# A change to a kernel

A Trainium2 kernel in raw Bass. Each change is traced through the code before it is run; then its result is given, and at the end why.

## The inputs

The reference program's inputs, by name, type and shape:

~~~text
x: float32 [2, 512, 128]
ctx_768: float32 [2, 32, 96]
L0_attn_W_attn: float32 [128, 384]
L0_attn_b_attn: float32 [384]
L0_attn_W_proj: float32 [128, 128]
L0_attn_b_proj: float32 [128]
L0_xattn_Wq: float32 [128, 1024]
L0_xattn_Wk: float32 [96, 1024]
L0_xattn_Wv: float32 [96, 1024]
L0_xattn_Wo: float32 [1024, 128]
L0_xattn_bo: float32 [128]
L0_ffn_router_w: float32 [8, 128]
L0_ffn_gate_w: float32 [8, 352, 128]
L0_ffn_up_w: float32 [8, 352, 128]
L0_ffn_down_w: float32 [8, 128, 352]
~~~

## The kernel

This version passes the check below. Parts that the changes do not touch are left out, as marked.

~~~python
from contextlib import ExitStack
import concourse.bass as bass
from concourse import mybir
F32 = mybir.dt.float32
BF16 = mybir.dt.bfloat16
I32 = mybir.dt.int32
ALU = mybir.AluOpType
ACT = mybir.ActivationFunctionType
AX = mybir.AxisListType
P = 128
B, T, D = 2, 512, 128
QT = T // P
NT = B * QT
H, DH = 16, 8
GH = 4
NG = B * H // GH
GPB = H // GH
SC = 9 * DH
MP = 2
SA = SC + MP
VW = 32
CT, CW = 32, 96
XH, XD = 16, 64
XC = XH * XD // P
XS = XH * CT
E, I = 8, 352
IC = 3
IR = I - 2 * P
PW = 2 * D + 1
RR = 32
STRIPS = P // RR
NU = (NT * P + E * (RR - 1)) // RR
NS = -(-NU // STRIPS)
READS = ((0, 1), (1, 3), (3, 6), (6, NS))
FILLS = 5
WARM_AGAIN = 3
WARM_LATER = 20
WARM = 12
YB = 4
EPS = 1e-5
LN3_LAG = 4
TA = 5
ROUND = float(1 << 23)
UNITS = 12
KU = 2 * QT
CONST_W = 3 * P + NS * STRIPS + E + NT
def max_units():
    units = []
    for qt in reversed(range(QT)):
        heads = {3: 1, 2: 1, 1: 2, 0: 2}[qt]
        units += [(qt, j, heads) for j in range(0, GH, heads)]
    return units
def decoder_layer(nc, x, ctx_t, w_attn, b_attn_qk, b_attn_v, w_proj, b_proj, wq_t, wk, wv, wo, bo,
                  router_t, gate_up, down, consts, out):
    units = max_units()
    assert len(units) == UNITS
    with ExitStack() as ctx:
        def sb(name, shape, dt=F32):
            return ctx.enter_context(nc.sbuf_tensor(name, shape, dt))
        def sem(name):
            return ctx.enter_context(nc.semaphore(name))
        q_parts_dram = nc.dram_tensor("q_parts_dram", (B, 3, DH, H, T), BF16, kind="Internal").ap()
        k_parts_dram = nc.dram_tensor("k_parts_dram", (B, 5, DH, H, T), BF16, kind="Internal").ap()
        routed_dram = nc.dram_tensor("routed_dram", (NS * P, PW), F32, kind="Internal").ap()
        cst = sb("cst", [P, CONST_W])
        ident = cst[:, 0:P]
        o0 = 3 * P
        unit_index = cst[:, o0:o0 + NS * STRIPS]
# ... lines 69 to 88 left out
        xn_t = sb("xn_t", [P, B, T])
        stat = sb("stat", [P, 3, NT, 6])
        mv = sb("mv", [P, 3, NT, 2])
        var_eps = sb("var_eps", [P, 2, NT])
# ... lines 93 to 129 left out
        a_sb = sb("a_sb", [P, B, XS])
        bm_sb = sb("bm_sb", [P, B, 4, D])
        attn_t = xn[:, 0:QT, :].rearrange("p t d -> p (t d)")
        xn2 = xn[:, QT:NT, :]
        xn2_t = xn_t
        xn3_t = sb("xn3_t", [P, P])
        x1 = sb("x1", [P, NT, D])
        xm = sb("xm", [P, 2, XH])
        xe = sb("xe", [P, 2, XS])
        xp = sb("xp", [P, 2, XS])
        xs_sum = sb("xs_sum", [P, 2, XH])
        xp_t = sb("xp_t", [P, 2, XS])
        row = sb("row", [P, NT, PW])
        xn3, x2 = row[:, :, 0:D], row[:, :, D:2 * D]
        row_token = row[:, :, 2 * D].bitcast(I32)
        logit_max = sb("logit_max", [P, NT])
# ... lines 146 to 153 left out
        shift = sb("shift", [P, E])
        beyond = sb("beyond", [P, NT - TA, E])
        slot_e = sb("slot_e", [P, NT, E])
        slot_f = sb("slot_f", [P, NT])
# ... lines 158 to 162 left out
        empty_row = sb("empty_row", [P, PW])
        routed_t = sb("routed_t", [P, 2, P])
        act_gate = sb("act_gate", [P, 2, I])
        hidden = sb("hidden", [P, 2, I])
        warm = sb("warm", [P, T], BF16)
        warm_act = sb("warm_act", [P, 1])
        ps = ctx.enter_context(nc.psum_tensor("ps", [P, 8, T], F32))
        names = """x0_in x1_in warm_ready ln1_sums w_attn_in bias_in const_in ctx_in wkv_in wqo_in proj_in xbias_in
            router_in experts_in const_ready ones_ready dve_chain pool_chain ln1_stats rstd1
            xn_ready xn_tr xn_t_ready qk_mm v_mm v_ready full_ready hi_ready rest_ready mid_ready
            low_ready parts_out0 parts_out1 stack0_first stack0_in stack1_first stack1_in ones_in
            kt_mm kt_read vt_mm vt_read kv_blk_zero a_mm a_read bm_mm bm_read unit_ready unit_read
            mparts_ready m_tr m_t_ready m_rows_even m_rows_odd st_ready exp_done masked pv_done
            o_copied o_tr attn_ready attn_tr attn_t_ready x1_mm x1_ready ln2_stats xn2_ready xn2_tr
            xn2_t_ready xs_mm ln2_sums ln3_sums xmax_ready xsum_ready xsub_ready xexp_done
            xinv_ready xp_ready xp_tr xp_t_ready x2_mm x2_ready ln3_stats xn3_ready xn3_tr
            xn3_t_ready logits_mm chosen_ready counts_mm slot_ready experts_known zero_ready
            zero_out scattered routed_in0 routed_in1 routed_in2 routed_in3 routed_tr routed_t_ready
            gate_mm up_mm silu_done hidden_ready hidden_tr hidden_t_ready y_mm y_ready out_done0
            out_done1 out_done2 out_done3 units_counted beyond_found old_slots beyond_chosen
            shift_known units_placed unit_batch_known bm_ready rstd2 rstd3 vg_ready xb_ready
            gate_up_copied down_copied last_down_copied""".split()
        s = {n: sem(n) for n in names}
        block = ctx.enter_context(nc.Block())
        def bank(n):
            return ps[:, n, :]
        def logits(lo, hi):
            return bank(5 if lo < TA else 1)[:, lo * E:hi * E]
        S_BANK = (0, 1)
        ST_BANK = (2, 4)
        O_BANK = 6
        MISC = 7
        PREP_BANK = (0, 6)
        def tile_offsets(engine, which, n, most):
            registers = [engine.alloc_register(f"offset{which}_{n}_{j}") for j in range(STRIPS)]
            engine.load(registers, unit_expert[0:1, which, STRIPS * n:STRIPS * (n + 1)])
            return [engine.snap(reg, donate=True, min_val=0, max_val=most) for reg in registers]
        @block.sync
        def _(sp):
            sp.dma_start(x_sb[:, 0:QT, :], x[0].rearrange("(t p) d -> p t d", p=P)).then_inc(s["x0_in"], 16)
            sp.dma_start(cst[:], consts).then_inc(s["const_in"], 16)
            sp.dma_start(w_attn_sb[:], w_attn).then_inc(s["w_attn_in"], 16)
            sp.dma_start(x_sb[:, QT:NT, :], x[1].rearrange("(t p) d -> p t d", p=P)).then_inc(s["x1_in"], 16)
            sp.dma_start(ctx_sb[:], ctx_t).then_inc(s["ctx_in"], 16)
            sp.dma_start(wk_sb, wk).then_inc(s["wkv_in"], 16)
            sp.dma_start(wv_sb, wv).then_inc(s["wkv_in"], 16)
            sp.dma_start(wq_sb, wq_t.rearrange("(c p) d -> p c d", p=P)).then_inc(s["wqo_in"], 16)
            sp.dma_start(wo_sb, wo.rearrange("(c p) d -> p c d", p=P)).then_inc(s["wqo_in"], 16)
            def max_rows(i):
                sp.wait_ge(s["m_t_ready"], i + 1)
                for c in range(MP):
                    sp.dma_start(qs[SC + c:SC + c + 1, GH * i:GH * (i + 1), :],
                                 m_t[GH * c:GH * (c + 1), :]).then_inc(s["m_rows_odd" if i % 2 else "m_rows_even"], 16)
            for b in range(B):
                out_sem = s[f"parts_out{b}"]
                for p, ready in enumerate(("hi_ready", "mid_ready", "low_ready")):
                    for w, dst in ((0, q_parts_dram), (1, k_parts_dram)):
                        sp.wait_ge(s[ready], 2 * b + w + 1)
                        if w == 1 and p < 2:
                            sp.dma_start(dst[b, p:p + 4:3].rearrange("c d h t -> (d h) c t"),
                                         part[:, w, p, b, :].unsqueeze(1).to_broadcast([P, 2, T])).then_inc(out_sem, 16)
                        else:
                            sp.dma_start(dst[b, p], part[:, w, p, b, :]).then_inc(out_sem, 16)
                sp.wait_ge(out_sem, 16 * 6)
# ... lines 227 to 254 left out
        def _(act):
            def copy(dst, src):
                return nc.scalar.activation(dst, src, ACT.Copy)
            act.dma_start(b_qk_sb[:], b_attn_qk).then_inc(s["bias_in"], 16)
            act.dma_start(b_v_sb[:], b_attn_v.partition_broadcast(P)).then_inc(s["bias_in"], 16)
            act.wait_ge(s["warm_ready"], 1)
            nc.scalar.activation(warm_act[:], warm[:, 0:1], ACT.Exp)
            def transposed(b):
                act.wait_ge(s["xn_tr"], b + 1)
                copy(xn_t[:, b, :], bank(b)).then_inc(s["xn_t_ready"], 1)
            def qk_parts(b):
                act.wait_ge(s["bias_in"], 32)
                for w in range(2):
                    n = 2 * b + w
                    act.wait_ge(s["qk_mm"], n + 1)
                    nc.scalar.activation(full[:, w, b, :], bank(2 + w), ACT.Identity,
                                         bias=b_qk_sb[:, w:w + 1]).then_inc(s["full_ready"], 1)
                    nc.scalar.activation(part[:, w, 0, b, :], bank(2 + w), ACT.Identity,
                                         bias=b_qk_sb[:, w:w + 1]).then_inc(s["hi_ready"], 1)
                for w in range(2):
                    act.wait_ge(s["rest_ready"], 2 * b + w + 1)
                    copy(part[:, w, 1, b, :], rest[:, w, b, :]).then_inc(s["mid_ready"], 1)
            def context(w, product, read, blk):
                act.wait_ge(s["kv_blk_zero"], 2)
                act.wait_ge(s[product], 1)
                for half in range(2):
                    rows = slice(64 * half, 64 * half + 64)
                    copy(blk[rows, :, :, half, :], ps[rows, 4 + w, :].rearrange("p (c b j) -> p c b j", c=XC, b=B))\
                        .then_inc(s[read], 1)
            transposed(0)
# ... lines 285 to 296 left out
            for n in range(2):
                act.wait_ge(s["a_mm"], n + 1)
                copy(a_sb[:, :, n * 256:(n + 1) * 256].rearrange("p b (c j) -> p b c j", c=4),
                     ps[:, 2 + n, :].rearrange("p (c b j) -> p b c j", c=4, b=B)).then_inc(s["a_read"], 1)
            def o_copy(i):
                act.wait_ge(s["pv_done"], QT * (i + 1))
                if i >= 1:
                    act.wait_ge(s["o_tr"], i)
                copy(o_sb[:, :], bank(O_BANK)).then_inc(s["o_copied"], 1)
            def m_copy(i):
                act.wait_ge(s["m_tr"], i + 1)
                if i >= 1:
                    act.wait_ge(s["m_rows_even" if i % 2 else "m_rows_odd"], 16 * MP * ((i - 1) // 2 + 1))
                copy(m_t[:, :], bank(MISC)[0:MP * GH, 0:T // 2].bitcast(BF16)).then_inc(s["m_t_ready"], 1)
            def exps(i, kt):
                for pair in range(2):
                    u = KU * i + 2 * kt + pair
                    act.wait_ge(s["st_ready"], u + 1)
                    if i >= 1:
                        act.wait_ge(s["pv_done"], QT * (i - 1) + kt + 1)
                    bk = ST_BANK[pair]
                    nc.scalar.activation(probs[:, kt, 2 * pair:2 * pair + 2, kt * P:T],
                                         ps[:, bk:bk + 2, kt * P:T], ACT.Exp,
                                         scale=float(DH) ** -0.5).then_inc(s["exp_done"], 1)
            m_copy(0)
            act.wait_ge(s["bm_mm"], 1)
            copy(bm_sb[:].rearrange("p b c d -> p (b c d)"),
                 ps[:, 4:6, :].rearrange("p a n -> p (a n)")).then_inc(s["bm_read"], 1)
            for i in range(NG):
                exps(i, 0)
                if i >= 1:
                    o_copy(i - 1)
                if i + 1 < NG:
                    m_copy(i + 1)
                for kt in range(1, QT):
                    exps(i, kt)
            o_copy(NG - 1)
            def norm3(t):
                act.wait_ge(s["rstd3"], t + 1)
                nc.scalar.activation(xn3[:, t, :], x2[:, t, :], ACT.Identity, scale=rstd3[:, t:t + 1],
                                     bias=shift3[:, t:t + 1]).then_inc(s["xn3_ready"], 1)
            def st_d(t):
                act.wait_ge(s["xsub_ready"], t + 1)
                nc.scalar.activation(xe[:, t % 2, :], xe[:, t % 2, :], ACT.Exp,
                                     scale=float(XD) ** -0.5).then_inc(s["xexp_done"], 1)
            def st_e(t):
                act.wait_ge(s["xp_tr"], t + 1)
                if t >= 2:
                    act.wait_ge(s["x2_mm"], t - 1)
                copy(xp_t[:, t % 2, :], bank(4)).then_inc(s["xp_t_ready"], 1)
            def st_f(t):
                act.wait_ge(s["xn3_tr"], t + 1)
                if t >= 1:
                    act.wait_ge(s["logits_mm"], t)
                copy(xn3_t[:], bank(2)[:, 0:P]).then_inc(s["xn3_t_ready"], 1)
            for step in range(2, NT + 5):
                late = step >= NT + 2
                for fn, lag in ((st_d, 2), (st_e, 3), (norm3, 5), (st_f, 5)) if late else \
                        ((st_d, 2), (norm3, 5), (st_e, 3), (st_f, 5)):
                    if 0 <= step - lag < NT:
                        fn(step - lag)
                if step == 2:
                    act.wait_ge(s["attn_tr"], 2)
                    act.wait_ge(s["x1_mm"], 1)
                    copy(attn_t[:], bank(PREP_BANK[1])).then_inc(s["attn_t_ready"], 1)
                if step == QT:
                    act.wait_ge(s["xn2_tr"], 2)
                    copy(xn2_t[:, 1, :], bank(PREP_BANK[1])).then_inc(s["xn2_t_ready"], 1)
            def mx_a(n):
                act.wait_ge(s["routed_tr"], n + 1)
                if n >= 2:
                    act.wait_ge(s["up_mm"], n - 1)
                copy(routed_t[:, n % 2, :], bank(0)[:, 0:P]).then_inc(s["routed_t_ready"], 1)
            def mx_b(n):
                act.wait_ge(s["gate_mm"], n + 1)
                if n >= 2:
                    act.wait_ge(s["hidden_ready"], n - 1)
                nc.scalar.activation(act_gate[:, n % 2, :], bank(1 + n % 2)[:, 0:I], ACT.Silu)\
                    .then_inc(s["silu_done"], 1)
            def mx_c(n):
                act.wait_ge(s["hidden_tr"], n + 1)
                if n >= 2:
                    act.wait_ge(s["y_mm"], n - 1)
                copy(hidden_t[:, n % 2, 0:2, :], bank(5)[:, 0:2 * P].rearrange("p (c q) -> p c q", c=2))
                copy(hidden_t[0:IR, n % 2, 2, :], bank(5)[0:IR, 2 * P:3 * P]).then_inc(s["hidden_t_ready"], 1)
            def copy_down(n):
                if n >= 2:
                    act.wait_ge(s["y_mm"], n - 1)
                offs = tile_offsets(act, 1, n, (E - 1) * IC * D)
                for j, off in list(enumerate(offs))[1:STRIPS - 1]:
                    copy(down_unit[:, n % 2, j - 1, :], down_sb[:, bass.ds(off, IC * D)])\
                        .then_inc(s["down_copied"], 1)
            nc.scalar.activation(warm_act[:], warm[:, 0:1], ACT.Silu)
# ... lines 390 to 393 left out
            for step in range(NS + 4):
                for fn, lag in ((mx_a, 0), (mx_b, 1), (mx_c, 2)):
                    if 0 <= step - lag < NS:
                        fn(step - lag)
                if 2 <= step - 2 < NS:
                    copy_down(step - 2)
        @block.gpsimd
        def _(pool):
# ... lines 402 to 408 left out
            def link(ins):
                chain[0] += 1
                ins.then_inc(s["pool_chain"], 1)
                pool.wait_ge(s["pool_chain"], chain[0])
            def inv_std(ln, b):
                pool.wait_ge(s[f"ln{ln + 1}_stats"], QT * (b + 1))
                tiles = slice(b * QT, (b + 1) * QT)
                link(nc.gpsimd.tensor_scalar(var_eps[:, ln, tiles], mv[:, ln, tiles, 1], EPS, None, ALU.add))
                nc.gpsimd.tensor_tensor(rstd[:, ln, tiles], var_eps[:, ln, tiles], neg_half[:, tiles], ALU.pow)\
                    .then_inc(s[f"rstd{ln + 1}"], 1)
# ... lines 419 to 426 left out
            pool.wait_ge(s["xbias_in"], 32)
            nc.gpsimd.tensor_tensor(xb[:], x_sb[:], b_proj_sb[:, :].unsqueeze(1).to_broadcast([P, NT, D]), ALU.add)\
                .then_inc(s["xb_ready"], 1)
            pool.wait_ge(s["bm_read"], 1)
            first_head = bm_sb[0:CT, :, 0, :]
            nc.gpsimd.tensor_tensor(first_head, first_head, bo_sb[0:CT, :].unsqueeze(1).to_broadcast([CT, B, D]),
                                    ALU.add).then_inc(s["bm_ready"], 1)
            pool.wait_ge(s["v_ready"], B)
            for i in range(NG):
# ... lines 436 to 449 left out
            def inv_std3(t):
                pool.wait_ge(s["ln3_stats"], t + 1)
                link(nc.gpsimd.tensor_scalar(var3[:, t:t + 1], mv[:, 2, t, 1:2], EPS, None, ALU.add))
                nc.gpsimd.tensor_scalar(neg_mean[:, t:t + 1], mv[:, 2, t, 0:1], -1.0, None, ALU.mult)
                link(nc.gpsimd.tensor_tensor(rstd3[:, t:t + 1], var3[:, t:t + 1], neg_half[:, 0:1], ALU.pow))
                nc.gpsimd.tensor_tensor(shift3[:, t:t + 1], neg_mean[:, t:t + 1], rstd3[:, t:t + 1], ALU.mult)\
                    .then_inc(s["rstd3"], 1)
            def probabilities(t):
                pool.wait_ge(s["xinv_ready"], t + 1)
                if t >= 2:
                    pool.wait_ge(s["xp_tr"], t - 1)
                nc.gpsimd.tensor_tensor(xp[:, t % 2, :].rearrange("p (h j) -> p h j", h=XH),
                                        xe[:, t % 2, :].rearrange("p (h j) -> p h j", h=XH),
                                        xs_sum[:, t % 2, :].unsqueeze(2).to_broadcast([P, XH, CT]), ALU.mult)\
                    .then_inc(s["xp_ready"], 1)
# ... lines 465 to 472 left out
            for t in range(NT):
                pool.wait_ge(s["xn3_ready"], t + 1)
                pool.wait_ge(s["x2_ready"], t + 1)
                pool.wait_ge(s["slot_ready"], 1 if t < TA else 2)
                nc.gpsimd.indirect_dma_start(routed_dram, bass.IndirectOffsetOnAxis(ap=slot[:, t:t + 1], axis=0),
                                             row[:, t, :], None).then_inc(s["scattered"], 16)
# ... lines 479 to 488 left out
        def _(dve):
            chain = [0]
            def link(ins):
                chain[0] += 1
                ins.then_inc(s["dve_chain"], 1)
                dve.wait_ge(s["dve_chain"], chain[0])
            v = nc.vector
            for b in range(B):
                dve.wait_ge(s[f"x{b}_in"], 16)
                for t in range(b * QT, (b + 1) * QT):
                    v.bn_stats(stat[:, 0, t, :], x_sb[:, t, :]).then_inc(s["ln1_sums"], 1)
                for t in range(b * QT, (b + 1) * QT):
                    dve.wait_ge(s["ln1_sums"], t + 1)
                    v.bn_aggr(mv[:, 0, t, :], stat[:, 0, t, :]).then_inc(s["ln1_stats"], 1)
                if b == 0:
                    v.memset(ones_bf[:], 1.0)
# ... lines 505 to 515 left out
            for b in range(B):
# ... lines 517 to 530 left out
                v.tensor_tensor(v_sb[:, b * QT:(b + 1) * QT, :, :].rearrange("p t h d -> p t (h d)"),
                                ps[:, 6 + b, :].rearrange("p (t n) -> p t n", t=QT),
                                b_v_sb[:, :].unsqueeze(1).to_broadcast([P, QT, D]), ALU.add)\
                    .then_inc(s["v_ready"], 1)
            def maxima(i, lo, hi):
                if lo == 0 and i >= 2:
                    dve.wait_ge(s["mparts_ready"], i - 1)
                for u in range(lo, hi):
                    qt, j, heads = units[u]
                    dve.wait_ge(s["unit_ready"], UNITS * i + u + 1)
                    w = (qt + 1) * P
                    v.tensor_reduce(mx[:, i % 2, qt, j:j + heads],
                                    bank(S_BANK[u % 2])[:, 0:heads * w].rearrange("p (h k) -> p h k", h=heads),
                                    AX.X, ALU.max).then_inc(s["unit_read"], 1)
            def max_parts(i):
                dve.wait_ge(s["unit_read"], UNITS * (i + 1))
                if i >= 1:
                    dve.wait_ge(s["m_tr"], i)
                hi, low = mparts[:, :, 0, :], mparts[:, :, 1, :]
                link(v.tensor_scalar(hi, mx[:, i % 2], -1.0, None, ALU.mult))
                v.scalar_tensor_tensor(out=low, in0=mx[:, i % 2], scalar=-1.0, in1=hi, op0=ALU.mult,
                                       op1=ALU.subtract).then_inc(s["mparts_ready"], 1)
            def attn_out(i):
                dve.wait_ge(s["o_tr"], i + 1)
                o = bank(MISC).rearrange("p (t h w) -> p t h w", t=QT, h=GH)
                link(v.reciprocal(den[:], o[:, :, :, DH]))
                b, g = i // GPB, i % GPB
                v.tensor_tensor(attn[:, b * QT:(b + 1) * QT, GH * g:GH * (g + 1), :], o[:, :, :, 0:DH],
                                den[:].unsqueeze(3).to_broadcast([P, QT, GH, DH]), ALU.mult)\
                    .then_inc(s["attn_ready"], 1)
# ... lines 561 to 563 left out
            def x1_add(b):
                dve.wait_ge(s["x1_mm"], b + 1)
                dve.wait_ge(s["xb_ready"], 1)
                tiles = slice(b * QT, (b + 1) * QT)
                v.tensor_tensor(x1[:, tiles, :], bank(PREP_BANK[b] + 1).rearrange("p (t d) -> p t d", t=QT),
                                xb[:, tiles, :], ALU.add).then_inc(s["x1_ready"], 1)
            def ln2_sums(b):
                dve.wait_ge(s["x1_ready"], b + 1)
                for t in range(b * QT, (b + 1) * QT):
                    v.bn_stats(stat[:, 1, t, :], x1[:, t, :]).then_inc(s["ln2_sums"], 1)
            def ln2_stats(b):
                for t in range(b * QT, (b + 1) * QT):
                    dve.wait_ge(s["ln2_sums"], t + 1)
                    v.bn_aggr(mv[:, 1, t, :], stat[:, 1, t, :]).then_inc(s["ln2_stats"], 1)
            def norm2(b):
                dve.wait_ge(s["rstd2"], b + 1)
                dve.wait_ge(s["ln2_stats"], QT * (b + 1))
                if b >= 1:
                    dve.wait_ge(s["xn2_tr"], b)
                for t in range(b * QT, (b + 1) * QT):
                    v.tensor_scalar(xn2[:, t % QT, :], x1[:, t, :], mv[:, 1, t, 0:1], rstd[:, 1, t:t + 1],
                                    ALU.subtract, ALU.mult).then_inc(s["xn2_ready"], 1)
            for i in range(NG):
# ... lines 587 to 596 left out
                if i + 2 < NG:
                    maxima(i + 2, 6, UNITS)
                    max_parts(i + 2)
                if i == NG - 2:
                    x1_add(0)
                    ln2_sums(0)
                    ln2_stats(0)
                    norm2(0)
            def heads(ap):
                return ap.rearrange("p (h j) -> p h j", h=XH)
            def over_keys(ap):
                return ap.unsqueeze(2).to_broadcast([P, XH, CT])
            def xmax(t):
                dve.wait_ge(s["xs_mm"], t + 1)
                v.tensor_reduce(xm[:, t % 2, :], heads(bank(t % 2)), AX.X, ALU.max).then_inc(s["xmax_ready"], 1)
            def xsub(t):
                dve.wait_ge(s["xmax_ready"], t + 1)
                if t >= 2:
                    dve.wait_ge(s["xp_ready"], t - 1)
                v.tensor_tensor(heads(xe[:, t % 2, :]), heads(bank(t % 2)), over_keys(xm[:, t % 2, :]),
                                ALU.subtract).then_inc(s["xsub_ready"], 1)
            def xsum(t):
                dve.wait_ge(s["xexp_done"], t + 1)
                v.tensor_reduce(xs_sum[:, t % 2, :], heads(xe[:, t % 2, :]), AX.X, ALU.add).then_inc(s["xsum_ready"], 1)
            def xinv(t):
                dve.wait_ge(s["xsum_ready"], t + 1)
                v.reciprocal(xs_sum[:, t % 2, :], xs_sum[:, t % 2, :]).then_inc(s["xinv_ready"], 1)
            def x2_add(t):
                dve.wait_ge(s["x2_mm"], t + 1)
                v.tensor_tensor(x2[:, t, :], bank(3)[:, 0:P], x1[:, t, :], ALU.add).then_inc(s["x2_ready"], 1)
            def ln3_sums(t):
                dve.wait_ge(s["x2_ready"], t + 1)
                v.bn_stats(stat[:, 2, t, :], x2[:, t, :]).then_inc(s["ln3_sums"], 1)
            def ln3_stats(t):
                dve.wait_ge(s["ln3_sums"], t + 1)
                v.bn_aggr(mv[:, 2, t, :], stat[:, 2, t, :]).then_inc(s["ln3_stats"], 1)
            xmax(0)
            xsub(0)
            attn_out(NG - 1)
            def step_work(step):
                for fn, lag in ((xsub, 2), (xmax, 1), (xsum, 2), (x2_add, 4), (xinv, 2), (ln3_sums, 4), (ln3_stats, 4)):
                    if 0 <= step - lag < NT and (step, fn) != (2, xsub):
                        fn(step - lag)
                    if (step, fn) == (3, xmax):
                        x1_add(1)
                        ln2_sums(1)
                        ln2_stats(1)
                    if (step, fn) == (4, xmax):
                        norm2(1)
            def choose(batch, lo, hi):
                dve.wait_ge(s["logits_mm"], hi)
                n = hi - lo
                lg = logits(lo, hi).rearrange("p (t e) -> p t e", t=n)
                link(v.tensor_reduce(logit_max[:, lo:hi], lg, AX.X, ALU.max))
                if n <= 2:
                    for t in range(lo, hi):
                        ranked = v.scalar_tensor_tensor(out=first[:, t], in0=lg[:, t - lo], scalar=logit_max[:, t:t + 1],
                                                        in1=first_rank, op0=ALU.is_equal, op1=ALU.mult)
                    link(ranked)
                else:
                    link(v.tensor_tensor(first[:, lo:hi], lg, logit_max[:, lo:hi].unsqueeze(2).to_broadcast([P, n, E]),
                                         ALU.is_equal))
                    link(v.tensor_tensor(first[:, lo:hi], first[:, lo:hi],
                                         first_rank.unsqueeze(1).to_broadcast([P, n, E]), ALU.mult))
                link(v.tensor_reduce(first_max[:, lo:hi], first[:, lo:hi], AX.X, ALU.max))
                v.tensor_tensor(chosen_bf[:, lo:hi], first[:, lo:hi],
                                first_max[:, lo:hi].unsqueeze(2).to_broadcast([P, n, E]), ALU.is_equal)\
                    .then_inc(s["chosen_ready"], 1)
            def counted(batch, n):
                c = bank(6 + batch)
                return c[:, 0:E], c[:, E:E + n * E].rearrange("p (t e) -> p t e", t=n)
            def over_t(ap, n):
                return ap.unsqueeze(1).to_broadcast([P, n, E])
            def slots_first():
                dve.wait_ge(s["counts_mm"], 1)
                dve.wait_ge(s["chosen_ready"], 1)
                count, rank = counted(0, TA)
                link(v.tensor_scalar(units_so_far[:, 0], count, (RR - 1) / (2.0 * RR), ROUND, ALU.add, ALU.add))
                link(v.tensor_scalar(units_new[:, 0], units_so_far[:, 0], ROUND, None, ALU.subtract))
                link(v.tensor_tensor_scan(units_end[:, 1:1 + E], units_new[:, 0], zeros_e[:], 0.0, ALU.add, ALU.add))
                start = units_end[:, 0:E]
                link(v.scalar_tensor_tensor(out=slot_e[:, 0:TA], in0=over_t(start, TA), scalar=float(RR), in1=rank,
                                            op0=ALU.mult, op1=ALU.add))
                link(v.tensor_tensor(slot_e[:, 0:TA], slot_e[:, 0:TA], chosen_bf[:, 0:TA], ALU.mult))
                link(v.tensor_reduce(slot_f[:, 0:TA], slot_e[:, 0:TA], AX.X, ALU.add))
                v.tensor_copy(slot[:, 0:TA], slot_f[:, 0:TA]).then_inc(s["slot_ready"], 1)
                link(v.tensor_tensor(old_end[:], start, units_new[:, 0], ALU.add))
            def slots_second():
                n = NT - TA
                dve.wait_ge(s["counts_mm"], 2)
                dve.wait_ge(s["chosen_ready"], 2)
                count, rank = counted(1, n)
                old_start, start = units_end[:, 0:E], units_end[:, E:2 * E]
                tiles = slice(TA, NT)
                v.tensor_scalar(units_so_far[:, 1], count, (RR - 1) / (2.0 * RR), ROUND, ALU.add, ALU.add)\
                    .then_inc(s["units_counted"], 1)
                v.scalar_tensor_tensor(out=beyond[:], in0=over_t(units_new[:, 0], n), scalar=float(RR), in1=rank,
# ... lines 694 to 696 left out
                v.tensor_tensor_scan(units_end[:, 1 + E:1 + 2 * E], units_new[:, 1], zeros_e[:], units_end[:, E:E + 1],
                                     ALU.add, ALU.add).then_inc(s["units_placed"], 1)
                v.scalar_tensor_tensor(out=slot_e[:, tiles], in0=over_t(old_start, n), scalar=float(RR), in1=rank,
                                       op0=ALU.mult, op1=ALU.add).then_inc(s["old_slots"], 1)
                dve.wait_ge(s["beyond_found"], 1)
                v.tensor_tensor(beyond[:], beyond[:], chosen_bf[:, tiles], ALU.mult).then_inc(s["beyond_chosen"], 1)
# ... lines 703 to 708 left out
                link(v.scalar_tensor_tensor(out=beyond[:], in0=beyond[:], scalar=float(RR), in1=over_t(shift[:], n),
                                            op0=ALU.mult, op1=ALU.mult))
                link(v.tensor_tensor(slot_e[:, tiles], slot_e[:, tiles], beyond[:], ALU.add))
                link(v.tensor_reduce(slot_f[:, tiles], slot_e[:, tiles], AX.X, ALU.add))
                v.tensor_copy(slot[:, tiles], slot_f[:, tiles]).then_inc(s["slot_ready"], 1)
            for step in range(2, NT + LN3_LAG):
# ... lines 715 to 734 left out
            def mx_b(n):
                dve.wait_ge(s["silu_done"], n + 1)
                dve.wait_ge(s["up_mm"], n + 1)
                if n >= 2:
                    dve.wait_ge(s["hidden_tr"], n - 1)
                v.tensor_tensor(hidden[:, n % 2, :], bank(3 + n % 2)[:, 0:I], act_gate[:, n % 2, :], ALU.mult)\
                    .then_inc(s["hidden_ready"], 1)
            def mx_d(n):
                dve.wait_ge(s["y_mm"], n + 1)
                for c, (n0, _) in enumerate(READS):
                    if n == n0:
                        dve.wait_ge(s[f"routed_in{c}"], 16)
                if n >= YB:
                    dve.wait_ge(s[f"out_done{n % YB}"], 16 * (n // YB))
                v.tensor_tensor(y_sb[:, n % YB, :], bank(6 + n % 2)[:, 0:D], routed[:, n, D:2 * D], ALU.add)\
                    .then_inc(s["y_ready"], 1)
            def copy_last_down(n):
                if n >= 2:
                    dve.wait_ge(s["y_mm"], n - 1)
                j = STRIPS - 1
                off = dve.value_load(unit_expert[0:1, 1, STRIPS * n + j:STRIPS * n + j + 1],
                                     min_val=0, max_val=(E - 1) * IC * D)
                v.tensor_copy(down_unit[:, n % 2, j - 1, :], down_sb[:, bass.ds(off, IC * D)])\
                    .then_inc(s["last_down_copied"], 1)
            def copy_gate_up(n):
                if n >= 2:
                    dve.wait_ge(s["up_mm"], n - 1)
                offs = tile_offsets(dve, 0, n, (E - 1) * 2 * I)
                for j, off in list(enumerate(offs))[1:]:
                    v.tensor_copy(gate_up_unit[:, n % 2, j - 1, :], gate_up_sb[:, bass.ds(off, 2 * I)])\
                        .then_inc(s["gate_up_copied"], 1)
# ... lines 766 to 780 left out
        def _(pe):
            def mm(o, lhs, rhs, start=True, stop=True):
                return nc.tensor.matmul(o, lhs, rhs, start=start, stop=stop)
            pe.wait_ge(s["warm_ready"], 1)
# ... lines 785 to 787 left out
            def transpose_input(b):
                for t in range(QT):
                    n = b * QT + t
                    pe.wait_ge(s["xn_ready"], n + 1)
                    last = nc.tensor.transpose(bank(b)[:, t * P:(t + 1) * P], xn[:, n, :], ident)
                last.then_inc(s["xn_tr"], 1)
            def qkv(b):
                pe.wait_ge(s["w_attn_in"], 16)
                pe.wait_ge(s["xn_t_ready"], b + 1)
                for w in range(2):
                    if b >= 1:
                        pe.wait_ge(s["hi_ready"], w + 1)
                    mm(bank(2 + w), w_attn_sb[:, w * D:(w + 1) * D], xn_t[:, b, :]).then_inc(s["qk_mm"], 1)
                for t in range(QT):
                    last = mm(bank(6 + b)[:, t * D:(t + 1) * D], xn_t[:, b, t * P:(t + 1) * P],
                              w_attn_sb[:, 2 * D:3 * D])
                last.then_inc(s["v_mm"], 1)
            def context(w, name, wt):
                for c in range(XC):
                    last = mm(bank(4 + w)[:, c * B * CT:(c + 1) * B * CT], wt[:, c * P:(c + 1) * P], ctx_sb[:])
                last.then_inc(s[name], 1)
# ... lines 809 to 818 left out
            def fold_a(c):
                if c == 0:
                    pe.wait_ge(s["wqo_in"], 32)
                    pe.wait_ge(s["kt_read"], 2)
                    pe.wait_ge(s["hi_ready"], 2 * B)
                last = mm(bank(2 + c // 4)[:, (c % 4) * P:(c % 4 + 1) * P], wq_sb[:, c, :],
                          k_blk[:, c].rearrange("p b h j -> p (b h j)"))
                if c % 4 == 3:
                    last.then_inc(s["a_mm"], 1)
            def fold_b(c):
                if c == 0:
                    pe.wait_ge(s["vt_read"], 2)
                rows = slice(64 * (c % 2), 64 * (c % 2) + 64)
                for b in range(B):
                    last = mm(ps[rows, 4 + b, (c // 2) * D:(c // 2 + 1) * D],
                              v_blk[:, c, b].rearrange("p h j -> p (h j)"), wo_sb[:, c, :])
                if c == XC - 1:
                    last.then_inc(s["bm_mm"], 1)
            def scores(i, lo, hi):
                for u in range(lo, hi):
                    qt, j0, heads = units[u]
# ... lines 840 to 849 left out
            def max_transposes(i):
                pe.wait_ge(s["mparts_ready"], i + 1)
                if i >= 3:
                    pe.wait_ge(s["attn_ready"], i - 2)
                for qt in range(QT):
                    last = nc.tensor.transpose(bank(MISC)[0:MP * GH, qt * P // 2:(qt + 1) * P // 2].bitcast(BF16),
                                               mparts[:, qt].rearrange("p c h -> p (c h)"), ident_bf)
                last.then_inc(s["m_tr"], 1)
            def scores_t(i, kt, pair):
                if kt == 0 and pair == 0:
                    pe.wait_ge(s["m_rows_odd" if i % 2 else "m_rows_even"], 16 * MP * (i // 2 + 1))
                u = KU * i + 2 * kt + pair
                if u >= 2:
# ... lines 863 to 870 left out
            def weighted(i, kt):
                pe.wait_ge(s["masked"], KU * i + 2 * kt + 2)
                pe.wait_ge(s["vg_ready"], QT * i + kt + 1)
                if kt == 0 and i >= 1:
                    pe.wait_ge(s["o_copied"], i)
                for j in range(GH):
                    last = mm(ps[VW * j:VW * (j + 1), O_BANK, kt * P:T], vg[:, kt, j, :], probs[:, kt, j, kt * P:T],
                              start=(kt == 0), stop=(kt == QT - 1))
                last.then_inc(s["pv_done"], 1)
            def o_transposes(i):
                pe.wait_ge(s["o_copied"], i + 1)
                pe.wait_ge(s["m_t_ready"], min(i + 3, NG))
                if i >= 1:
                    pe.wait_ge(s["attn_ready"], i)
                for qt in range(QT):
                    last = nc.tensor.transpose(bank(MISC)[:, qt * P:(qt + 1) * P], o_sb[:, qt * P:(qt + 1) * P], ident)
                last.then_inc(s["o_tr"], 1)
# ... lines 888 to 902 left out
            def attn_transposes(b):
                pe.wait_ge(s["attn_ready"], GPB * (b + 1))
                if b == 0:
                    pe.wait_ge(s["unit_read"], UNITS * NG)
                for t in range(QT):
                    last = nc.tensor.transpose(bank(PREP_BANK[b])[:, t * P:(t + 1) * P],
                                               attn[:, b * QT + t].rearrange("p h d -> p (h d)"), ident)
                last.then_inc(s["attn_tr"], 1)
            def project(b):
                pe.wait_ge(s["proj_in"], 16)
                pe.wait_ge(s["attn_t_ready"], b + 1)
                for t in range(QT):
                    last = mm(bank(PREP_BANK[b] + 1)[:, t * P:(t + 1) * P], attn_t[:, t * P:(t + 1) * P], w_proj_sb[:])
                last.then_inc(s["x1_mm"], 1)
            def xn2_transposes(b):
                for t in range(QT):
                    pe.wait_ge(s["xn2_ready"], b * QT + t + 1)
                    last = nc.tensor.transpose(bank(PREP_BANK[b])[:, t * P:(t + 1) * P], xn2[:, t, :], ident)
                last.then_inc(s["xn2_tr"], 1)
            def cross_scores(t):
                pe.wait_ge(s["xn2_t_ready"], t // QT + 1)
                if t >= 2:
                    pe.wait_ge(s["xsub_ready"], t - 1)
                mm(bank(t % 2), xn2_t[:, t // QT, (t % QT) * P:(t % QT + 1) * P], a_sb[:, t // QT, :])\
                    .then_inc(s["xs_mm"], 1)
            for i in range(NG):
# ... lines 929 to 942 left out
                    if kt == 0 and i + 1 < NG:
                        max_transposes(i + 1)
                    if kt == 1 and i >= 1:
                        o_transposes(i - 1)
                    if i + 2 < NG:
                        scores(i + 2, 3 * kt + 2, 3 * kt + 3)
                    if (i, kt) == (NG - 2, 0):
                        attn_transposes(0)
                    if (i, kt) == (NG - 2, 1):
                        project(0)
                    if (i, kt) == (NG - 1, 0):
                        xn2_transposes(0)
                    if (i, kt) == (NG - 1, 2):
                        cross_scores(0)
            cross_scores(1)
            weighted(NG - 1, QT - 1)
            o_transposes(NG - 1)
            attn_transposes(1)
            pe.wait_ge(s["exp_done"], KU * NG)
            def st_e(t):
                pe.wait_ge(s["xp_ready"], t + 1)
                if t >= 1:
                    pe.wait_ge(s["xp_t_ready"], t)
                for c in range(4):
                    last = nc.tensor.transpose(bank(4)[:, c * P:(c + 1) * P], xp[:, t % 2, c * P:(c + 1) * P], ident)
                last.then_inc(s["xp_tr"], 1)
            def st_e2(t):
                pe.wait_ge(s["xp_t_ready"], t + 1)
                if t == 0:
                    pe.wait_ge(s["bm_ready"], 1)
                if t >= 1:
                    pe.wait_ge(s["x2_ready"], t)
                for c in range(4):
                    last = mm(bank(3)[:, 0:D], xp_t[:, t % 2, c * P:(c + 1) * P], bm_sb[:, t // QT, c, :],
                              start=(c == 0), stop=(c == 3))
                last.then_inc(s["x2_mm"], 1)
            def st_f(t):
                pe.wait_ge(s["xn3_ready"], t + 1)
                if t >= 1:
                    pe.wait_ge(s["xn3_t_ready"], t)
                nc.tensor.transpose(bank(2)[:, 0:P], xn3[:, t, :], ident).then_inc(s["xn3_tr"], 1)
            def st_f2(t):
                pe.wait_ge(s["xn3_t_ready"], t + 1)
                if t == 0:
                    pe.wait_ge(s["router_in"], 16)
                if t == TA:
                    pe.wait_ge(s["xsub_ready"], NT)
                mm(logits(t, t + 1), xn3_t[:], router_sb[:]).then_inc(s["logits_mm"], 1)
            def counts(batch, lo, hi):
                o = bank(6 + batch)
                if batch == 0:
                    pe.wait_ge(s["xn2_t_ready"], B)
                    pe.wait_ge(s["x1_ready"], B)
                started = []
                def add(place, lhs, t, stop=False):
                    started.append(1)
                    return mm(o[:, place * E:(place + 1) * E], lhs, chosen_bf[:, t, :], start=len(started) == 1, stop=stop)
                for t in range(lo):
                    add(0, unit_share[:], t)
                    for k in range(hi - lo):
                        add(1 + k, ones_bf[:], t)
                pe.wait_ge(s["chosen_ready"], batch + 1)
                for t in range(lo, hi):
                    add(0, unit_share[:], t)
                for t in range(lo, hi):
                    for before in range(lo, t):
                        add(1 + t - lo, ones_bf[:], before)
                    last = add(1 + t - lo, before_bf, t, stop=t == hi - 1)
                last.then_inc(s["counts_mm"], 1)
            for step in range(2, NT + 5):
                late = step >= NT + 2
                for fn, lag in ((st_e, 3), (st_e2, 3), (st_f, 5), (st_f2, 5)) if late else \
                        ((st_e, 3), (cross_scores, 0), (st_f, 5), (st_e2, 3), (st_f2, 5)):
                    if 0 <= step - lag < NT and (step, fn) != (QT, cross_scores):
                        fn(step - lag)
                    if (step, fn) == (TA + 5, st_f2):
                        counts(0, 0, TA)
                    if (step, fn) == (2, cross_scores):
                        project(1)
                    if (step, fn) == (QT, st_e):
                        xn2_transposes(1)
                    if (step, fn) == (QT, st_e2):
                        cross_scores(QT)
            counts(1, TA, NT)
            pe.wait_ge(s["experts_in"], 32)
            pe.wait_ge(s["experts_known"], 2)
            first_gate_up = {}
            def find_gate_up(n):
                first_gate_up[n] = pe.value_load(unit_expert[0:1, 0, STRIPS * n:STRIPS * n + 1],
                                                 min_val=0, max_val=(E - 1) * 2 * I)
            find_gate_up(0)
            for _ in range(WARM_LATER):
                mm(bank(0), warm[:, 0:P], warm[:])
            def mx_a(n):
                for c, (n0, _) in enumerate(READS):
                    if n == n0:
                        pe.wait_ge(s[f"routed_in{c}"], 16)
                if n >= 1:
                    pe.wait_ge(s["routed_t_ready"], n)
                nc.tensor.transpose(bank(0)[:, 0:P], routed[:, n, 0:D], ident).then_inc(s["routed_tr"], 1)
            def mx_b(n):
                off = first_gate_up[n]
                pe.wait_ge(s["routed_t_ready"], n + 1)
                pe.wait_ge(s["gate_up_copied"], (STRIPS - 1) * (n + 1))
                for start, base, name, free in ((0, 1, "gate_mm", "silu_done"), (I, 3, "up_mm", "hidden_ready")):
                    if n >= 2:
                        pe.wait_ge(s[free], n - 1)
                    mm(bank(base + n % 2)[0:RR, 0:I], routed_t[:, n % 2, 0:RR], gate_up_sb[:, bass.ds(off + start, I)])
                    for j in range(1, STRIPS):
                        strip = slice(RR * j, RR * (j + 1))
                        last = mm(bank(base + n % 2)[strip, 0:I], routed_t[:, n % 2, strip],
                                  gate_up_unit[:, n % 2, j - 1, start:start + I])
                    last.then_inc(s[name], 1)
            def mx_c(n):
                pe.wait_ge(s["hidden_ready"], n + 1)
                if n >= 1:
                    pe.wait_ge(s["hidden_t_ready"], n)
                nc.tensor.transpose(bank(5)[:, 0:P], hidden[:, n % 2, 0:P], ident)
                nc.tensor.transpose(bank(5)[:, P:2 * P], hidden[:, n % 2, P:2 * P], ident)
                nc.tensor.transpose(bank(5)[0:IR, 2 * P:3 * P], hidden[:, n % 2, 2 * P:I], ident)\
                    .then_inc(s["hidden_tr"], 1)
            def mx_d(n):
# ... lines 1065 to 1071 left out
                for c, rows in enumerate((P, P, IR)):
                    ends = dict(start=(c == 0), stop=(c == IC - 1))
                    mm(bank(6 + n % 2)[0:RR, 0:D], hidden_t[0:rows, n % 2, c, 0:RR],
                       down_sb[0:rows, bass.ds(off + c * D, D)], **ends)
                    for j in range(1, STRIPS):
                        strip = slice(RR * j, RR * (j + 1))
                        last = mm(bank(6 + n % 2)[strip, 0:D], hidden_t[0:rows, n % 2, c, strip],
                                  down_unit[0:rows, n % 2, j - 1, c * D:(c + 1) * D], **ends)
                last.then_inc(s["y_mm"], 1)
            for step in range(NS + 3):
                if 1 <= step < NS:
                    find_gate_up(step)
                for fn, lag in ((mx_a, 0), (mx_b, 1), (mx_c, 2), (mx_d, 3)):
                    if 0 <= step - lag < NS:
                        fn(step - lag)
def kernel(**inputs):
    import numpy as _np
# ... lines 1089 to 1128 left out
    for name, v in arrays.items():
        v = _np.ascontiguousarray(v)
        feed[f"in_{name}"] = v
        args[name] = nc.dram_tensor(f"in_{name}", v.shape, _mybir.dt.from_np(v.dtype), kind="ExternalInput").ap()
    out = nc.dram_tensor("out_0", (B, T, D), F32, kind="ExternalOutput").ap()
# ... lines 1134 to 1137 left out
~~~

## The check

Each version is built for the chip and then run in the instruction-level simulator with its race detector on. The run must end, and the outputs must be finite and agree with the reference within bounds. A version can fail by a data race, a semaphore race, a deadlock, NaN or inf, wrong values, a read of memory that it has not written, or a refusal by the build. The simulator fills memory that was never written with NaN and refuses most reads of bytes that still belong to an earlier tile.

## Change 1, to the kernel above

~~~diff
--- before.py
+++ after.py
@@ -192,6 +192,8 @@
         ST_BANK = (2, 4)
         O_BANK = 6
         MISC = 7
+        def x2_ps(t):
+            return bank(3)[:, (t % 2) * P:(t % 2 + 1) * P]
         PREP_BANK = (0, 6)
         def tile_offsets(engine, which, n, most):
             registers = [engine.alloc_register(f"offset{which}_{n}_{j}") for j in range(STRIPS)]
@@ -331,8 +333,12 @@
                 for kt in range(1, QT):
                     exps(i, kt)
             o_copy(NG - 1)
+            def x2_copy(t):
+                act.wait_ge(s["x2_mm"], t + 1)
+                copy(x2[:, t, :], x2_ps(t)).then_inc(s["x2_ready"], 1)
             def norm3(t):
                 act.wait_ge(s["rstd3"], t + 1)
+                act.wait_ge(s["x2_ready"], t + 1)
                 nc.scalar.activation(xn3[:, t, :], x2[:, t, :], ACT.Identity, scale=rstd3[:, t:t + 1],
                                      bias=shift3[:, t:t + 1]).then_inc(s["xn3_ready"], 1)
             def st_d(t):
@@ -351,8 +357,8 @@
                 copy(xn3_t[:], bank(2)[:, 0:P]).then_inc(s["xn3_t_ready"], 1)
             for step in range(2, NT + 5):
                 late = step >= NT + 2
-                for fn, lag in ((st_d, 2), (st_e, 3), (norm3, 5), (st_f, 5)) if late else \
-                        ((st_d, 2), (norm3, 5), (st_e, 3), (st_f, 5)):
+                for fn, lag in ((x2_copy, 4), (st_d, 2), (st_e, 3), (norm3, 5), (st_f, 5)) if late else \
+                        ((x2_copy, 4), (st_d, 2), (norm3, 5), (st_e, 3), (st_f, 5)):
                     if 0 <= step - lag < NT:
                         fn(step - lag)
                 if step == 2:
@@ -621,12 +627,9 @@
             def xinv(t):
                 dve.wait_ge(s["xsum_ready"], t + 1)
                 v.reciprocal(xs_sum[:, t % 2, :], xs_sum[:, t % 2, :]).then_inc(s["xinv_ready"], 1)
-            def x2_add(t):
+            def ln3_sums(t):
                 dve.wait_ge(s["x2_mm"], t + 1)
-                v.tensor_tensor(x2[:, t, :], bank(3)[:, 0:P], x1[:, t, :], ALU.add).then_inc(s["x2_ready"], 1)
-            def ln3_sums(t):
-                dve.wait_ge(s["x2_ready"], t + 1)
-                v.bn_stats(stat[:, 2, t, :], x2[:, t, :]).then_inc(s["ln3_sums"], 1)
+                v.bn_stats(stat[:, 2, t, :], x2_ps(t)).then_inc(s["ln3_sums"], 1)
             def ln3_stats(t):
                 dve.wait_ge(s["ln3_sums"], t + 1)
                 v.bn_aggr(mv[:, 2, t, :], stat[:, 2, t, :]).then_inc(s["ln3_stats"], 1)
@@ -634,7 +637,7 @@
             xsub(0)
             attn_out(NG - 1)
             def step_work(step):
-                for fn, lag in ((xsub, 2), (xmax, 1), (xsum, 2), (x2_add, 4), (xinv, 2), (ln3_sums, 4), (ln3_stats, 4)):
+                for fn, lag in ((xsub, 2), (xmax, 1), (xsum, 2), (ln3_sums, 4), (xinv, 2), (ln3_stats, 4)):
                     if 0 <= step - lag < NT and (step, fn) != (2, xsub):
                         fn(step - lag)
                     if (step, fn) == (3, xmax):
@@ -967,14 +970,17 @@
                     last = nc.tensor.transpose(bank(4)[:, c * P:(c + 1) * P], xp[:, t % 2, c * P:(c + 1) * P], ident)
                 last.then_inc(s["xp_tr"], 1)
             def st_e2(t):
+                pe.wait_ge(s["x1_ready"], t // QT + 1)
+                if t >= 2:
+                    pe.wait_ge(s["x2_ready"], t - 1)
+                    pe.wait_ge(s["ln3_sums"], t - 1)
+                mm(x2_ps(t), ident, x1[:, t, :], start=True, stop=False)
                 pe.wait_ge(s["xp_t_ready"], t + 1)
                 if t == 0:
                     pe.wait_ge(s["bm_ready"], 1)
-                if t >= 1:
-                    pe.wait_ge(s["x2_ready"], t)
                 for c in range(4):
-                    last = mm(bank(3)[:, 0:D], xp_t[:, t % 2, c * P:(c + 1) * P], bm_sb[:, t // QT, c, :],
-                              start=(c == 0), stop=(c == 3))
+                    last = mm(x2_ps(t), xp_t[:, t % 2, c * P:(c + 1) * P], bm_sb[:, t // QT, c, :],
+                              start=False, stop=(c == 3))
                 last.then_inc(s["x2_mm"], 1)
             def st_f(t):
                 pe.wait_ge(s["xn3_ready"], t + 1)
~~~

### Trace

1. Hunks, in order.
 - Helper `x2_ps(t)`: columns 0:128 of bank 3 for even t, columns 128:256 of bank 3 for odd t.
 - ScalarE: new `x2_copy(t)`, from `x2_ps(t)` to `x2[:, t, :]`, increments `x2_ready`. `norm3` gains a wait on `x2_ready`.
 - ScalarE schedule: `(x2_copy, 4)` goes first in both orders.
 - VectorE: `x2_add` is removed, with its `x2_ready` increment. `ln3_sums` waits on `x2_mm` and runs `bn_stats` directly on `x2_ps(t)`.
 - VectorE schedule: `ln3_sums` takes the place of `x2_add` before `xinv`.
 - TensorE `st_e2`: new waits on `x1_ready`, `x2_ready >= t - 1` and `ln3_sums >= t - 1`. An identity matmul puts x1 into `x2_ps(t)`, and four matmuls accumulate onto it. The old `x2_ready >= t` wait goes.

2. Shapes and legality. `x2_ps(t)` is [128, 128] fp32, 512 bytes per partition, and both halves end at column 256 of 512. `ident` is [128, 128] and `x1[:, t, :]` is [128, 128], so `ident.T @ x1` is x1 in the right layout. ScalarE and VectorE may read PSUM, and `bn_stats` has that one tensor input. The copy writes fp32 to SBUF. Nothing here is illegal.

3. Does the accumulation give x1 + cross output? The identity matmul has `start=True`; the other four have `start=False`, the last with `stop=True`. The start clears the written-bits of the whole bank, including the other half's. By then the other half's group of t-1 has had all its matmuls issued before it in TensorE order, and matmuls complete in program order by the Trainium skill (the TensorE page). Bits are cleared, not data, so `x2_ps(t-1)` remains intact. Values hold.

4. Who writes x1 before TensorE reads it? `x1_add(b)` increments `x1_ready` once per batch. For t = 0..3 the wait is 1, for t = 4..7 it is 2. `x1_add(1)` runs at VectorE step 3, and `st_e2(4)` at TensorE step 7. Data is present and ordered.

5. Reuse of a half. At t = 2 the waits are `x2_ready >= 1` and `ln3_sums >= 1`, covering both readers of t = 0. At t = 7 they are 6 and 6, covering t = 5. Each increments once per tile, in order on one engine. The same bytes are never overwritten early. At t = 0 bank 3 was last an `exps` bank, and `pe.wait_ge(s["exp_done"], KU * NG)` comes before these loops.

6. Is there a deadlock from `x2_copy` standing first? At ScalarE step 4, `x2_copy(0)` waits for `x2_mm >= 1`, from TensorE step 3. That needs `xp_t_ready >= 1`, from ScalarE step 3. In general `x2_copy(t)` at step t+4 needs `st_e2(t)` at step t+3, whose `xp_t_ready >= t+1` comes from ScalarE step t+3 and whose reuse waits come from step t+2. VectorE's `ln3_sums(t-2)` at step t+2 follows `xsum(t)`, which needs `st_d(t)` on ScalarE, also step t+2, after `x2_copy(t-2)`. No cycle. The last: `x2_copy(7)` at step 11, `norm3(7)` at step 12, inside `range(2, NT + 5)`.

7. Consumers of x2. GpSimd's scatter waits for `x2_ready >= t + 1`, and that increment now follows the write by ScalarE. `norm3(t)` waits for the same count, so same-engine read-after-write is covered. `rstd3` still follows `ln3_stats`, which follows `ln3_sums`. Closed by `act.wait_ge(s["x2_ready"], t + 1)`.

8. What orders the two readers of bank 3 against each other? ScalarE: `act.wait_ge(s["x2_mm"], t + 1)` then the copy. VectorE: `dve.wait_ge(s["x2_mm"], t + 1)` then `bn_stats`. Both open on the same increment and read the same 128 columns in all four quadrants.
 For t = 0, VectorE at step 4 does `xsub(2)`, `xmax(3)`, `norm2(1)`, `xsum(2)`, then `ln3_sums(0)`. `xsum(2)` waits `xexp_done >= 3`, from `st_d(2)`, which ScalarE issues after `x2_copy(0)`; issue order alone puts the copy ahead there, if ScalarE completes in order. The same holds at t = 1 through 5, since `st_d(t+2)` follows `x2_copy(t)`.
 At t = 6, step 10: `xsum(8)` does not exist and `st_d(8)` does not exist. VectorE's step 10 is then `ln3_sums(6)` with only `x2_mm >= 7`, and ScalarE's is `x2_copy(6)` with the same. Nothing orders these two. The Trainium skill (the PSUM page) counts a ScalarE read with a VectorE read on one bank and quadrant as a collision.

9. Does TensorE write bank 3 while the other half is read? The old wait, `x2_ready >= t`, kept `st_e2(t)` after the only read of t-1. The new waits reach only t-2. Take t = 1, TensorE step 4. `if t >= 2` is skipped, so the identity matmul into columns 128:256 is gated by `x1_ready >= 1` and by whatever TensorE did before it: `st_e(1)` (`xp_ready >= 2`, `xp_t_ready >= 1`), then `xn2_transposes(1)`, whose last wait is `xn2_ready >= 8`, from `norm2(1)`.
 ScalarE's `x2_copy(0)` at step 4 waits only for `x2_mm >= 1`. `xp_t_ready >= 1` comes from ScalarE step 3, before that copy. VectorE's `ln3_sums(0)` comes after `norm2(1)` in VectorE's own order, so the increment TensorE waited for precedes that read.
 So the matmul of t = 1 and both reads of t = 0 in bank 3 have no order, whatever is assumed about ScalarE completion.

10. Is it an isolated trip? Middle, t = 4, TensorE step 7: `st_f(2)` waits `xn3_ready >= 3`, from `norm3(2)` at ScalarE step 7, issued after `x2_copy(3)`. That helps for ScalarE by queue order. For VectorE, `ln3_sums(3)` at its step 7 comes after `xsum(5)`; TensorE's waits, `ln3_sums >= 3` and `xsub_ready >= 6` in `cross_scores(7)`, stop short of it. The matmul of t = 4 may run beside `bn_stats` of t = 3. Last trip, t = 7, step 10: `late` is true, and the order is `st_e, st_e2`, so even `st_f` no longer stands before; `ln3_sums >= 6` again leaves out t = 6.

11. Do disjoint columns save it? The PSUM page measures collisions for a TensorE write with a read by either engine at disjoint columns of the same bank and quadrant. Both halves are in bank 3 and span all 128 partitions, so all four quadrants are shared. The printed layout also keeps banks apart elsewhere: `bank(5 if lo < TA else 1)` for logits, `bank(6 + batch)` for counts.

12. Weighing. Values, reuse, legality and progress hold. The remaining fault is a bank conflict in bank 3: matmul of t against both reads of t-1, first at t = 1, and ScalarE against VectorE at t = 6. The missing order is in the code on every schedule, though a check that looked only at overlapping bytes would not see the matmul pair. The forecast is a race report on PSUM bank 3.

Verdict before the run: it fails with a data race (chance of passing: 17 in 100).

### Result

The version failed with a data race.

~~~text
PsumBankConflict: PSUM bank conflict (core 0): PE WRITE(ps) and the earlier Activation READ(ps) both use PSUM bank 3, partitions 0-31, and nothing orders them: the earlier instruction is Activation instruction #114 and engine PE is only synchronized with Activation instructions through #113.
Prior Instruction I-441 : ACT Activation wait:S[x2_mm]>=1 out=[dt.float32@row_set+128:[[2056, 128], [1, 128]]] in=[dt.float32@ps_set+1536:[[4096, 128], [1, 128]], 0, 1, 0] func=ActivationFunctionType.Copy  update:S[x2_ready]++1
Current Instruction I-3129 :  PE Matmult wait:S[x1_ready]>=1 out=[dt.float32@ps_set+1664:[[4096, 128], [1, 128]]] in=[dt.float32@x1_set+128:[[1024, 128], [1, 128]], dt.float32@cst_set:[[440, 128], [1, 128]]] start_tensor_calc=True stop_tensor_calc=False tile_size=(128, 128) tile_position=(0, 0) 
~~~

## Trying a fix

Step 9 found this: the PE write I-3129 at `ps_set+1664` is the identity matmul of t = 1, unordered against Activation #114, `x2_copy(0)`. Steps 8 and 10 name the sibling gaps. Bank 3 needs one access at a time: copy, `bn_stats`, then the next matmul.

~~~diff
--- before.py
+++ after.py
@@ -630,4 +630,5 @@
             def ln3_sums(t):
                 dve.wait_ge(s["x2_mm"], t + 1)
+                dve.wait_ge(s["x2_ready"], t + 1)
                 v.bn_stats(stat[:, 2, t, :], x2_ps(t)).then_inc(s["ln3_sums"], 1)
             def ln3_stats(t):
@@ -972,7 +973,7 @@
             def st_e2(t):
                 pe.wait_ge(s["x1_ready"], t // QT + 1)
-                if t >= 2:
-                    pe.wait_ge(s["x2_ready"], t - 1)
-                    pe.wait_ge(s["ln3_sums"], t - 1)
+                if t >= 1:
+                    pe.wait_ge(s["x2_ready"], t)
+                    pe.wait_ge(s["ln3_sums"], t)
                 mm(x2_ps(t), ident, x1[:, t, :], start=True, stop=False)
                 pe.wait_ge(s["xp_t_ready"], t + 1)
~~~

Matmul t now follows both reads of t - 1, and `bn_stats` follows the copy of its own tile. The new risk is a cycle: `st_e2(t)` at step t + 3 needs `ln3_sums(t - 1)`, which needs `x2_copy(t - 1)` and `st_d(t + 1)`, and these rest on TensorE's step t + 2 or earlier. No cycle appears. A hidden fault in left-out lines remains possible, but passing is likely. Chance of passing: 90 in 100.

The patched version passed the check.

The pass confirms that the two hunks together clear the reported conflict; neither was run alone, and the patched version was not run on a chip. The patch cures the fault. It gives up two overlaps: the matmul of t beside the reads of t - 1, and the copy beside `bn_stats` of one tile. The identity matmul and the statistics from PSUM stay, but the column halves no longer allow overlap.

## Why change 1 failed

The deciding rule is the Trainium skill's PSUM page: two engines on one bank × 32-partition quadrant must be ordered, whatever the columns. Before the change, `pe.wait_ge(s["x2_ready"], t)` kept each new group behind VectorE's `x2_add`, the only reader of bank 3 in this stage. A run on a chip could also go wrong: by that page an actual overlap raises `PSUM_COLLISION` and mostly gives the reader wrong data.

The trace in hindsight. Step 9 decided it and holds: the message names that very pair. Step 12's doubt whether the check looks only at overlapping bytes is settled: it reports disjoint columns of one bank.

Step 8's second fault, `bn_stats` beside the ScalarE copy, follows from the printed waits at t = 6, and equally at t = 7, provided that the left-out lines 715 to 734 of VectorE's loop add no wait that orders the pair; the message does not reach it. The patched version orders that pair through `ln3_sums`, which waits for `x2_ready`. The VectorE pairs of steps 9 and 10 are likewise not named by the message; the wait for `ln3_sums` >= t orders them.

To carry over. When a PSUM buffer is doubled by columns inside one bank and its reuse wait is loosened from t to t - 1, check each write against the other half's readers on other engines by bank and quadrant; when a second engine starts reading the same bank, check the two readers against each other too.
